# A change to a kernel

A Trainium2 kernel in raw Bass. Each change is traced through the code before it is run; then its result is given, and at the end why.

## The inputs

From the reference program:

~~~python
kernel_name = 'mk_adaln_d1_jaxref_r4_92e646'
~~~

The reference program's inputs, by name, type and shape:

~~~text
L0_attn_x: float32 [4, 2048, 256]
L0_attn_log_tau: float32 [64]
L0_attn_log_dt: float32 []
L0_attn_mix: float32 [256, 64]
L0_attn_D: float32 [256]
L0_attn_norm1_w: float32 [256]
L0_attn_norm1_b: float32 [256]
L0_attn_norm2_w: float32 [256]
L0_attn_norm2_b: float32 [256]
L0_attn_fc1_w: float32 [1024, 256]
L0_attn_fc1_b: float32 [1024]
L0_attn_fc2_w: float32 [256, 1024]
L0_attn_fc2_b: float32 [256]
L0_ffn_weight: float32 [256, 256]
L0_ffn_aux_weight1: float32 [256, 256]
L0_ffn_aux_weight2: float32 [256, 256]
L0_ffn_bias: float32 [256]
L0_c: float32 [4, 256]
L0_wmod: float32 [256, 1536]
~~~

## The kernel

This version passes the check below. Parts that the changes do not touch are left out, as marked.

~~~python
from contextlib import ExitStack
import concourse.bass as bass
from concourse import mybir
F32 = mybir.dt.float32
F32R = mybir.dt.float32r
ALU = mybir.AluOpType
ACT = mybir.ActivationFunctionType
P = 128
BANK = 512
EPS = 1e-5
GATE_MIN = 0.25
LOG1P_TERMS = 9
FC2_LAG = 3
HID_RING = 4
SLOT_CHANS = 16
SLOTS = 2
def adaln_block(nc, x, log_tau, log_dt, mix, D, n1w, n1b, n2w, n2b, fc1_w, fc1_b, fc2_w, fc2_b,
                w0, w1, w2, fbias, cond, wmod, out):
    B, T, C = x.shape
    N = mix.shape[1]
    HID = fc1_w.shape[0]
    G = T // P
    KB = C // P
    MB = HID // P
    HALF = P // 2
    TILES = G * B
    NMOD = wmod.shape[1] // C
    MOD_BANKS = NMOD * C // BANK
    SA, CA, GA, SB, CB, GB, GAB2 = range(NMOD + 1)
    BANK_CHANS = BANK // TILES
    CONV_BANKS = C // BANK_CHANS
    assert N == HALF and B * C == 2 * BANK and KB == 2 and G % 4 == 0 and 2 * HALF == P
    top = slice(0, HALF)
    bot = slice(HALF, P)
    with ExitStack() as ctx:
        def tile(stack, name, shape, dt=F32, side="left"):
            return stack.enter_context(nc.sbuf_tensor(name, shape, dt, side=side))
        def sem(name):
            return ctx.enter_context(nc.semaphore(name))
# ... lines 40 to 44 left out
        fb_t = tile(ctx, "fb_t", [P, C])
        ident = tile(ctx, "ident", [P, P])
        n2w_c = tile(ctx, "n2w_c", [P, KB])
        n2b_c = tile(ctx, "n2b_c", [P, KB])
# ... lines 49 to 55 left out
        rstd = tile(ctx, "rstd", [P, 2, 2, B])
# ... lines 57 to 71 left out
        times = tile(setup, "times", [P, 4, P])
        decay = tile(setup, "decay", [P, 3, P])
        ones = tile(setup, "ones", [P, P])
        f_first = tile(setup, "f_first", [HALF, P])
        gk = tile(setup, "gk", [HALF, 2, G + 1])
        modr = tile(setup, "modr", [B, NMOD + 1, C])
        gtmp = tile(setup, "gtmp", [B, 2, 2, C])
        b2r = tile(setup, "b2r", [B, C])
        mixb = tile(setup, "mixb", [P, C])
        f_all = tile(setup, "f_all", [P, G, P])
        wn = tile(setup, "wn", [P, 3, KB, C])
        wT = tile(setup, "wT", [P, 2, KB, C])
        m12 = tile(setup, "m12", [P, KB, C])
        wf = tile(setup, "wf", [P, KB, C])
        setup.close()
        conv = ExitStack()
        zh = tile(conv, "zh", [P, G, B, C])
        toep = tile(conv, "toep", [P, SLOTS, SLOT_CHANS, HALF])
        early = ExitStack()
        z = tile(early, "z", [P, 2, B, C], side="right")
        a_t = tile(early, "a_t", [P, B, C], side="right")
        sa_t = tile(early, "sa_t", [P, B, C], side="right")
        st = tile(early, "st", [P, 2, B, C], side="right")
        ym = tile(early, "ym", [P, 2, B, C], side="right")
        mixw = tile(early, "mixw", [P, C], side="right")
        w_z = tile(early, "w_z", [P, P], side="right")
        e_y = tile(early, "e_y", [P, P], side="right")
        d_g = tile(early, "d_g", [HALF, 1], side="right")
        kpad = tile(early, "kpad", [P, KB, P - 1], side="right")
        early.close()
        fc1_hi = tile(ctx, "fc1_hi", [P, KB, HID], F32R, side="right")
        fc1_lo = tile(ctx, "fc1_lo", [P, KB, HID], F32R, side="right")
        fc2_hi = tile(ctx, "fc2_hi", [P, MB, C], F32R, side="right")
        fc2_lo = tile(ctx, "fc2_lo", [P, MB, C], F32R, side="right")
        raw = ExitStack()
        w_raw = tile(raw, "w_raw", [P, 2, BANK], side="right")
        raw.close()
        conv.close()
        xr = tile(ctx, "xr", [P, 2, B, C])
        s1 = tile(ctx, "s1", [P, B, C])
        zn = tile(ctx, "zn", [P, B, C])
        zf = tile(ctx, "zf", [P, B, C])
        tb = tile(ctx, "tb", [P, B, C])
        gT = tile(ctx, "gT", [P, KB, BANK])
        g_hi = tile(ctx, "g_hi", [P, KB, BANK], F32R)
        g_lo = tile(ctx, "g_lo", [P, KB, BANK], F32R)
# ... lines 118 to 123 left out
        ps = ctx.enter_context(nc.psum_tensor("ps", [P, 8, BANK], F32))
        acc, f1, tr, fo = (ps[:, 2 * i:2 * i + 2, :] for i in range(4))
        def by_batch(pair):
            return pair.rearrange("p a n -> p (a n)").rearrange("p (b c) -> p b c", c=C)
        mod_d = nc.dram_tensor("mod_d", (B, NMOD + 1, C), F32, kind="Internal").ap()
        toep_d = nc.dram_tensor("toep_d", (HALF, C, HALF), F32, kind="Internal").ap()
# ... lines 130 to 140 left out
        mod_mm, mod_step, mod_copied, mod_a_rows, mod_rows = (sem("mod_mm"), sem("mod_step"), sem("mod_copied"),
                                                              sem("mod_a_rows"), sem("mod_rows"))
        wmod_a_in, mod_a_out = sem("wmod_a_in"), sem("mod_a_out")
        decay_done, mix_tr, mix_step, wz_tr, wz_done, dg_done = (sem("decay_done"), sem("mix_tr"), sem("mix_step"),
                                                                 sem("wz_tr"), sem("wz_done"), sem("dg_done"))
        k_mm, k_step, k_ready = sem("k_mm"), sem("k_step"), sem("k_ready")
        f_step, sums_done, f_ready, p_mm, p_done = sem("f_step"), sem("sums_done"), sem("f_ready"), sem("p_mm"), sem("p_done")
        ffn_tr, ffn_trd, ffn_mm, m12_done, wf_done, wf_split = (sem("ffn_tr"), sem("ffn_trd"), sem("ffn_mm"), sem("m12_done"),
                                                                sem("wf_done"), sem("wf_split"))
        bn_both, parts_both, mv_both, ve_both, rstd_both, nmr_both = (
            sem("bn_both"), sem("parts_both"), sem("mv_both"), sem("ve_both"), sem("rstd_both"), sem("nmr_both"))
        bn_done = [sem("bn_x1"), sem("bn_x2")]
        parts_done = [sem("parts_x1"), sem("parts_x2")]
        mv_done = [sem("mv_x1"), sem("mv_x2")]
        ve_done = [sem("ve_x1"), sem("ve_x2")]
        rstd_done = [sem("rstd_x1"), sem("rstd_x2")]
        nmr_done = [sem("nmr_x1"), sem("nmr_x2")]
        z_done, za_done, h_done, zh_done = sem("z_done"), sem("za_done"), sem("h_done"), sem("zh_done")
        z_mm, st_done, carried, y_mul, y_mm, y_added = sem("z_mm"), sem("st_done"), sem("carried"), sem("y_mul"), sem("y_mm"), sem("y_added")
        conv_mm, conv_added, p_added = sem("conv_mm"), sem("conv_added"), sem("p_added")
        wt_tr, wt_hi, wt_lo = sem("wt_tr"), sem("wt_hi"), sem("wt_lo")
        zn_done, zn_tr, gT_done, g_split = sem("zn_done"), sem("zn_tr"), sem("gT_done"), sem("g_split")
        fc1_mm, gelu_done, hid_split, fc2_mm = sem("fc1_mm"), sem("gelu_done"), sem("hid_split"), sem("fc2_mm")
        g_hi_done, hid_hi_done, f_hi_done = sem("g_hi_done"), sem("hid_hi_done"), sem("f_hi_done")
        s1_done, s2_done, xg_done, x2_done = sem("s1_done"), sem("s2_done"), sem("xg_done"), sem("x2_done")
        zf_done, zf_tr, fT_done, f_split, f_mm = sem("zf_done"), sem("zf_tr"), sem("fT_done"), sem("f_split"), sem("f_mm")
        fb_done, tanh_done, gated, out_done = sem("fb_done"), sem("tanh_done"), sem("gated"), sem("out_done")
        def live(k):
            return not isinstance(k, int) or 0 <= k < G
        def after(k):
            return not isinstance(k, int) or k >= 0
        def sweep(eng, step, first, last, full_from, full_to):
            for t in range(first, full_from):
                step(t, t % 2)
            with eng.Fori(full_from // 2, (full_to + 1) // 2) as pair:
                for par in range(2):
                    step(pair * 2 + par, par)
            for t in range(full_to + 1, last + 1):
                step(t, t % 2)
        def kinds(t):
            return slice(0 if live(t + 2) else 1, 2 if live(t) else 1)
        FIRST_STEPS = dict(first=2, last=G + 2, full_from=4, full_to=G - 3)
        STEPS = dict(first=-1, last=G + 1, full_from=2, full_to=G - 3)
        def pieces(k):
            return enumerate([slice(0, B // 2), slice(B // 2, B)] if isinstance(k, int) and k == G - 1 else [slice(0, B)])
        def latest(i):
            return isinstance(i, int) and i == G
        def tb_of(k):
            return zn if isinstance(k, int) and k == G - 1 else tb
        def by_parts(n):
            return [slice(0, 1), slice(1, G)] if n == CONV_BANKS - 1 else [slice(0, G)]
        LAST_PIECE = 1
        def group(t, k):
            return t[:, k, :, :] if isinstance(k, int) else t[:, bass.ds(k, 1), :, :].rearrange("p o b c -> p (o b) c")
        def dram_group(t, k):
            return t[k, :, :, :] if isinstance(k, int) else t[bass.ds(k, 1), :, :, :].rearrange("o p b c -> (o p) b c")
        def conv_chans(n):
            return slice(n * BANK_CHANS, (n + 1) * BANK_CHANS)
        CONV_RING = (6, 7, 0, 1, 2, 3)
        def conv_bank(n):
            return ps[:, CONV_RING[n % len(CONV_RING)], :]
        def zfT_block(group_, k, b):
            if isinstance(group_, int) and group_ == G - 1:
                piece, place = b // (B // 2), k * (B // 2) + b % (B // 2)
                return tr[:, piece, place * P:(place + 1) * P]
            return fo[:, k, b * P:(b + 1) * P]
        def z_bank(par):
            return by_batch((acc, tr)[par])
        def over_batches(t):
            return t.unsqueeze(1).to_broadcast([P, B, C])
        def column(v):
            return v.rearrange("(k p) -> p k", p=P)
        def spread(v, parts):
            return v.unsqueeze(0).to_broadcast([parts, v.shape[0]])
        POOL_TABLES = 14
        N_SP = LOG1P_TERMS + 9
        FC1_BANKS = KB * HID // BANK
        WEIGHT_BANKS = FC1_BANKS + MB * C // BANK
        assert 2 * WEIGHT_BANKS + 4 <= CONV_BANKS
        def weight_bank_at(n):
            return n // 2 - 2 if n % 2 and 1 < n // 2 <= WEIGHT_BANKS + 1 else None
        block = ctx.enter_context(nc.Block())
        def weight_banks(fc1, fc2):
            banks = [fc1[:, k, q * BANK:(q + 1) * BANK] for k in range(KB) for q in range(HID // BANK)]
            return banks + [fc2[:, 2 * q:2 * q + 2, :].rearrange("p m c -> p (m c)") for q in range(MB // 2)]
        @block.sync
        def _(sp):
            def load_x(k, par):
                if not isinstance(k, int):
                    sp.wait_ge(x_in[par], (k - par) * 8)
                elif k >= 2:
                    sp.wait_ge(x_in[par], k // 2 * 16)
                sp.dma_start(group(h, k), dram_group(x_g, k)).then_inc(x_in[par], 16)
            with nc.allow_non_contiguous_dma(reason="columns of a few hundred words, once"):
                w = wmod.rearrange("(k p) n -> p k n", p=P)
# ... lines 236 to 244 left out
                sp.dma_start(dcol[:, 1, :], column(n1w)).then_inc(norm1_in, 16)
                sp.dma_start(drow[HALF:HALF + 1, :], spread(D, 1)).then_inc(norm1_in, 16)
            for i, w in enumerate((w0, w1, w2)):
                sp.dma_start(wn[:, i, :, :], w.rearrange("(k p) n -> p k n", p=P)).then_inc(ffn_in, 16)
            load_x(2, 0)
            load_x(3, 1)
            def columns():
                sp.dma_start(b2r[:, :], spread(fc2_b, B)).then_inc(b2_in, 16)
                sp.dma_start(fb_t[:, :], spread(fbias, P)).then_inc(columns_in, 16)
                with nc.allow_non_contiguous_dma(reason="columns of a few hundred words, once"):
                    sp.dma_start(n2w_c[:, :], column(n2w)).then_inc(columns_in, 16)
                    sp.dma_start(n2b_c[:, :], column(n2b)).then_inc(columns_in, 16)
                    sp.dma_start(fc1b_c[:, :], column(fc1_b)).then_inc(columns_in, 16)
            def rows(q, t, s):
                src = bass.AP(tensor=mod_d.tensor, offset=q * C, ap=[[0, P], [(NMOD + 1) * C, B], [1, C]])
                sp.dma_start(t[:, :, :], src).then_inc(s, 16)
# ... lines 261 to 278 left out
            def store_toep(k):
                row = kpad[:, k, :]
                src = bass.AP(tensor=row.tensor, offset=row.offset + HALF - 1, ap=[row.ap[0], [-1, HALF], [1, HALF]])
                sp.dma_start(toep_d[:, k * P:(k + 1) * P, :].rearrange("s c t -> c s t"), src).then_inc(k_out, 16)
# ... lines 283 to 291 left out
            def load_toep(slot):
                ring = slot % SLOTS
                for half in range(2):
                    src = toep_d[:, slot * SLOT_CHANS:(slot + 1) * SLOT_CHANS, :]
                    sp.dma_start(toep[half * HALF:(half + 1) * HALF, ring, :, :], src).then_inc(toep_in[ring], 16)
            sp.wait_ge(k_out, 16 * KB)
            sp.wait_ge(wf_split, 1)
            sp.wait_ge(p_done, G // B)
            for slot in range(SLOTS):
                load_toep(slot)
            sp.wait_ge(y_added, G)
            def load_weights(q):
                if q >= 2:
                    sp.wait_ge(wt_tr, q - 1)
                if q < FC1_BANKS:
                    k, m = q // (MB // 4), q % (MB // 4) * 4
                    src = fc1_w.rearrange("(m p) c -> p m c", p=P)[:, m:m + 4, k * P:(k + 1) * P]
                    dst = w_raw[:, q % 2, :].rearrange("p (m c) -> p m c", m=4)
                else:
                    m = (q - FC1_BANKS) * 2
                    src = fc2_w.rearrange("(k p) n -> p k n", p=P)[:, :, m * P:(m + 2) * P]
                    dst = w_raw[:, q % 2, :].rearrange("p (k n) -> p k n", k=KB)
                sp.dma_start(dst, src).then_inc(fc_in[q % 2], 16)
            for q in range(2):
                load_weights(q)
            for n in range(CONV_BANKS):
# ... lines 318 to 321 left out
                q = weight_bank_at(n)
                if q is not None and q + 2 < WEIGHT_BANKS:
                    load_weights(q + 2)
            def step(i, par):
                if live(i - 2):
                    for p, bs in pieces(i - 2):
                        sp.wait_ge(out_done, i - 1 + p)
                        sp.dma_start(dram_group(out_g, i - 2)[:, bs, :], tb_of(i - 2)[:, bs, :]).then_inc(stored, 16)
                if live(i):
                    if isinstance(i, int) and i == 0:
                        sp.wait_ge(conv_added, CONV_BANKS)
                    sp.dma_start(xr[:, par, :, :], dram_group(x_g, i)).then_inc(xr_in[par], 16)
# ... lines 334 to 336 left out
        def _(pool):
            steps = [0]
            def alone(ins):
                steps[0] += 1
                ins.then_inc(tables_set, 1)
                pool.wait_ge(tables_set, steps[0])
            def count(t, pattern, base):
                alone(pool.iota(t, pattern=pattern, base=base, channel_multiplier=0, allow_small_or_imprecise_dtypes=True))
            alone(pool.memset(ones[:, :], 1.0))
            pool.affine_select(out=ident[:, :], in_=ones[:, :], compare_op=ALU.is_equal, fill=0.0, base=0,
                               pattern=[[-1, P]], channel_multiplier=1).then_inc(ident_set, 1)
            pool.wait_ge(ident_set, 1)
            alone(pool.memset(mhalf[:, :, :], -0.5))
            count(times[:, 0, :], [[1, P]], 0)
            count(times[:, 3, 0:G], [[P, G]], 0)
            count(times[top, 1, :], [[-1, P]], P - 1)
            count(times[bot, 1, 0:HALF], [[-1, HALF]], HALF - 1)
            count(times[top, 2, :], [[1, P]], 1)
            count(times[bot, 2, HALF:P], [[1, HALF]], 1)
            alone(pool.memset(decay[bot, 1, HALF:P], 0.0))
            alone(pool.memset(e_y[bot, 0:HALF], 0.0))
            alone(pool.memset(kpad[:, :, :], 0.0))
            alone(pool.memset(f_all[bot, :, :], 1.0))
            alone(pool.memset(st[top, 0, :, :], 0.0))
            alone(pool.memset(gk[:, :, :], 0.0))
            assert steps[0] == POOL_TABLES
            def step(t, par):
                first = isinstance(t, int) and t == -1
                def modulate():
                    if first:
                        pool.wait_ge(a_in, 32)
                    pool.wait_ge(z_done, t + 2)
                    pool.tensor_tensor(z[:, 1 - par, :, :], z[:, 1 - par, :, :], a_t[:, :, :], ALU.mult).then_inc(za_done, 1)
                if live(t + 1) and not first:
                    modulate()
                if live(t + 2) or live(t):
                    pool.wait_ge(ve_both, t + 3)
                    pool.tensor_tensor(rstd[:, par, kinds(t), :], ve[:, kinds(t), :], mhalf[:, kinds(t), :], ALU.pow) \
                        .then_inc(rstd_both, 1)
                if first:
                    modulate()
                if live(t + 1):
                    pool.wait_ge(za_done, t + 2)
                    pool.tensor_tensor(group(h, t + 1), z[:, 1 - par, :, :], sa_t[:, :, :], ALU.add).then_inc(h_done, 1)
            for t in range(-2, FIRST_STEPS["first"]):
                step(t, t % 2)
            sweep(pool, step, **FIRST_STEPS)
            def rsqrt(which, n, par, bs=slice(0, B)):
                pool.wait_ge(ve_done[which], n)
                pool.tensor_tensor(rstd[:, par, which, bs], ve[:, which, bs], mhalf[:, which, bs], ALU.pow) \
                    .then_inc(rstd_done[which], 1)
            pool.wait_ge(p_done, G // B)
            for n in range(CONV_BANKS):
                for part, gs in enumerate(by_parts(n)):
                    hc = h[:, gs, :, conv_chans(n)]
                    pc = p_tab[:, gs, conv_chans(n)].unsqueeze(2).to_broadcast([P, gs.stop - gs.start, B, BANK_CHANS])
                    pool.wait_ge(conv_added, n + 1 + part)
                    pool.tensor_tensor(hc, hc, pc, ALU.add).then_inc(p_added, 1)
            pool.wait_ge(gates_in, 48)
            def main(i, par):
                if live(i - 1):
                    pool.wait_ge(xg_done, i)
                    for p, bs in pieces(i - 1):
                        pool.wait_ge(s2_done, i + p)
                        pool.tensor_tensor(xr[:, 1 - par, bs, :], s1[:, bs, :], xr[:, 1 - par, bs, :], ALU.add).then_inc(x2_done, 1)
                if latest(i):
                    for p, bs in pieces(i - 1):
                        rsqrt(1, i + p, 1 - par, bs)
                if live(i - 2):
                    for p, bs in pieces(i - 2):
                        pool.wait_ge(tanh_done, i - 1 + p)
                        pool.tensor_tensor(tb_of(i - 2)[:, bs, :], tb_of(i - 2)[:, bs, :], gb_t[:, bs, :], ALU.mult).then_inc(gated, 1)
                if live(i - 1) and not latest(i):
                    rsqrt(1, i, 1 - par)
                if live(i + 1):
                    rsqrt(0, i + 2, 1 - par)
                if live(i):
# ... lines 414 to 417 left out
                    else:
                        pool.wait_ge(xr_in[1], i * 8 + 8)
                    pool.tensor_tensor(xr[:, par, :, :], xr[:, par, :, :], gab2_t[:, :, :], ALU.add).then_inc(xg_done, 1)
            sweep(pool, main, **STEPS)
        @block.scalar
        def _(act):
            with nc.allow_non_contiguous_dma(reason="columns of a few hundred words, once"):
                for k in range(KB):
                    act.dma_start(condT[:, k, :], cond[:, k * P:(k + 1) * P].rearrange("b p -> p b")).then_inc(cond_in, 16)
                act.dma_start(logs[top, 0:1], log_tau.unsqueeze(1)).then_inc(logs_in, 16)
                act.dma_start(logs[bot, 0:1], log_tau.unsqueeze(1)).then_inc(logs_in, 16)
                act.dma_start(logs[:, 1:2], bass.AP(tensor=log_dt.tensor, offset=0, ap=[[0, P], [1, 1]])).then_inc(logs_in, 16)
            act.wait_ge(cond_in, 16 * KB)
# ... lines 431 to 433 left out
            act.wait_ge(sp_step, N_SP)
            act.wait_ge(tables_set, POOL_TABLES)
            act.activation(decay[:, 0, :], times[:, 0, :], ACT.Exp, scale=nega[:, 0:1])
            act.activation(decay[top, 1, :], times[top, 1, :], ACT.Exp, scale=nega[top, 0:1])
            act.activation(decay[bot, 1, 0:HALF], times[bot, 1, 0:HALF], ACT.Exp, scale=nega[bot, 0:1])
            act.activation(decay[:, 2, 0:G], times[:, 3, 0:G], ACT.Exp, scale=nega[:, 0:1])
            act.activation(e_y[top, :], times[top, 2, :], ACT.Exp, scale=nega[top, 0:1])
            act.activation(e_y[bot, HALF:P], times[bot, 2, HALF:P], ACT.Exp, scale=nega[bot, 0:1]).then_inc(decay_done, 1)
            def normed(out_of, in_of, which, par, done, bs=slice(0, B)):
                for b in range(bs.start, bs.stop):
                    last = act.activation(out_of[:, b, :], in_of[:, b, :], ACT.Identity,
                                          bias=nmr[:, par, which, b:b + 1], scale=rstd[:, par, which, b:b + 1])
                last.then_inc(done, 1)
            def z_of(k, par):
                act.wait_ge(nmr_both, k + 1)
                if after(k - 2):
                    act.wait_ge(h_done, k - 1)
                normed(z[:, par, :, :], group(h, k), 0, par, z_done)
            def half_states_of(k, par):
                act.wait_ge(z_mm, k + 1)
                if after(k - 2):
                    act.wait_ge(y_mul, k - 1)
                act.copy(st[bot, par, :, :], z_bank(par)[bot, :, :]).then_inc(st_done, 1)
            def zh_of(k, par):
                act.wait_ge(nmr_both, k + 3)
                normed(group(zh, k), group(h, k), 1, par, zh_done)
            def step(t, par):
                if live(t - 2):
                    half_states_of(t - 2, par)
                if live(t + 2):
                    z_of(t + 2, par)
                if live(t):
                    zh_of(t, par)
            def times_table(r):
                act.wait_ge(p_mm, r + 1)
                act.copy(p_tab[:, r * B:(r + 1) * B, :], by_batch((fo, f1)[r % 2])).then_inc(p_done, 1)
            step(-2, 0)
            act.wait_ge(ffn_tr, 1)
            act.copy(wT[:, :, :, :].rearrange("p a k c -> p a (k c)"), fo).then_inc(ffn_trd, 1)
            step(-1, 1)
            act.wait_ge(sums_done, 1)
            act.wait_ge(tables_set, POOL_TABLES)
            for g in range(G):
                last = act.activation(f_all[top, g, :], f_first[:, :], ACT.Identity,
                                      bias=gk[:, 1, g:g + 1], scale=decay[top, 2, g:g + 1])
            last.then_inc(f_ready, 1)
            act.wait_ge(ffn_mm, 1)
            act.copy(m12[:, :, :].rearrange("p k c -> p (k c)"), f1[:, 0, :]).then_inc(m12_done, 1)
            act.wait_ge(mod_mm, 2)
            step(0, 0)
            act.wait_ge(ffn_mm, 2)
            act.copy(wf[:, :, :].rearrange("p k c -> p (k c)"), f1[:, 1, :]).then_inc(wf_done, 1)
            times_table(0)
            times_table(1)
# ... lines 488 to 494 left out
            sweep(act, step, **FIRST_STEPS)
            act.wait_ge(y_added, G)
            for q, dst in enumerate(weight_banks(fc1_hi, fc2_hi)):
                act.wait_ge(wt_tr, q + 1)
                act.copy(dst, tr[:, q % 2, :]).then_inc(wt_hi, 1)
            act.wait_ge(conv_added, CONV_BANKS)
            def main(i, par):
                def gelu(m):
                    act.wait_ge(fc1_mm, i * MB + m + 1)
                    if m >= 2 or after(i - 1):
                        act.wait_ge(hid_split, i * MB + m - 1)
                    act.activation(gel[:, m % 2, :], f1[:, m % 2, :], ACT.Gelu, bias=fc1b_c[:, m:m + 1]).then_inc(gelu_done, 1)
                def channel_modulated(k, bs=slice(0, B)):
                    for b in range(bs.start, bs.stop):
                        last = act.activation(fT[:, k, b * P:(b + 1) * P], zfT_block(i - 1, k, b), ACT.Identity,
                                              bias=sb_c[:, k, b:b + 1], scale=cb_c[:, k, b:b + 1])
                    last.then_inc(fT_done, 1)
                if live(i):
                    gelu(0)
                def tanh():
                    for p, bs in pieces(i - 2):
                        act.wait_ge(fb_done, i - 1 + p)
                        act.activation(tb_of(i - 2)[:, bs, :], tb_of(i - 2)[:, bs, :], ACT.Tanh).then_inc(tanh_done, 1)
                if live(i - 2) and not latest(i):
                    tanh()
                if live(i):
# ... lines 521 to 560 left out
        def _(v):
            v.wait_ge(cond_exp, 1)
            v.tensor_scalar(sil[:, 0, :, :], sil[:, 0, :, :], 1.0, None, ALU.add).then_inc(sil_step, 1)
            v.wait_ge(sil_step, 1)
            v.reciprocal(sil[:, 1, :, :], sil[:, 0, :, :]).then_inc(sil_step, 1)
            v.wait_ge(sil_step, 2)
            v.tensor_tensor(sil[:, 0, :, :], sil[:, 1, :, :], condT[:, :, :], ALU.mult).then_inc(sil_step, 1)
            done = [0]
            def chain(ins):
                done[0] += 1
                ins.then_inc(sp_step, 1)
                v.wait_ge(sp_step, done[0])
# ... lines 573 to 583 left out
            chain(v.scalar_tensor_tensor(q, q, 1.0, s, ALU.add, ALU.mult))
            chain(v.tensor_scalar(pos, logs[:, :], 0.0, None, ALU.max))
            chain(v.scalar_tensor_tensor(q, q, 2.0, pos, ALU.mult, ALU.add))
            chain(v.scalar_tensor_tensor(nega[:, 0:1], q[:, 0:1], -1.0, q[:, 1:2], ALU.mult, ALU.mult))
            steps = [0]
            def mod(ins):
                steps[0] += 1
                ins.then_inc(mod_step, 1)
                v.wait_ge(mod_step, steps[0])
            def mod_bank(i, r):
                return v.tensor_copy(modr[:, 2 * i:2 * i + 2, :].rearrange("b a c -> b (a c)"), r)
            v.wait_ge(mod_mm, 1)
            mod(mod_bank(0, acc[0:B, 0, :]))
            v.tensor_scalar(modr[:, CA, :], modr[:, CA, :], 1.0, None, ALU.add).then_inc(mod_a_rows, 1)
            v.wait_ge(mod_mm, 2)
            mod_bank(1, acc[0:B, 1, :])
            mod_bank(2, f1[0:B, 0, :]).then_inc(mod_copied, 1)
            def gate_rows():
                v.wait_ge(mod_copied, 1)
                v.tensor_scalar(modr[:, CB, :], modr[:, CB, :], 1.0, None, ALU.add)
                gates = modr[:, GA:GB + 1:GB - GA, :]
                sign, size = gtmp[:, 0, :, :], gtmp[:, 1, :, :]
                v.tensor_scalar(sign, gates, 0.0, 2.0, ALU.is_ge, ALU.mult)
                mod(v.scalar_tensor_tensor(size, gates, -1.0, gates, ALU.mult, ALU.max))
                mod(v.tensor_scalar(size, size, GATE_MIN, None, ALU.max))
                mod(v.scalar_tensor_tensor(gates, sign, -1.0, size, ALU.add, ALU.mult))
                v.wait_ge(b2_in, 16)
                v.tensor_tensor(modr[:, GAB2, :], modr[:, GA, :], b2r[:, :], ALU.mult).then_inc(mod_rows, 1)
            def aggregate(which, bn_sem, parts_sem, mv_sem, ve_sem, n, bs=slice(0, B)):
                _, m0, s0, _, m1, s1_ = (bn[:, which, bs, i] for i in range(6))
                both, apart, spread_ = (mv[:, i, which, bs] for i in range(3))
                v.wait_ge(bn_sem, n)
                v.tensor_tensor(both, m0, m1, ALU.add)
                v.tensor_tensor(apart, m0, m1, ALU.subtract)
                v.scalar_tensor_tensor(spread_, s0, C * EPS, s1_, ALU.add, ALU.add).then_inc(parts_sem, 1)
                v.wait_ge(parts_sem, n)
                v.scalar_tensor_tensor(apart, apart, 0.25, apart, ALU.mult, ALU.mult).then_inc(mv_sem, 1)
                v.wait_ge(mv_sem, n)
                v.scalar_tensor_tensor(ve[:, which, bs], spread_, 1.0 / C, apart, ALU.mult, ALU.add).then_inc(ve_sem, 1)
            def bn_of(src, which, bs=slice(0, B)):
                for b in range(bs.start, bs.stop):
                    last = v.bn_stats(bn[:, which, b, :], src[:, b, :])
                return last
            def step(t, par):
                if live(t + 2):
                    if isinstance(t, int):
                        v.wait_ge(x_in[par], 16 * ((t + 2) // 2 + 1))
                    elif par == 0:
                        v.wait_ge(x_in[0], t * 8 + 32)
                    else:
                        v.wait_ge(x_in[1], t * 8 + 24)
                    last = bn_of(group(h, t + 2), 0)
                if live(t):
                    v.wait_ge(h_done, t + 1)
                    last = bn_of(group(h, t), 1)
                if live(t + 2) or live(t):
                    last.then_inc(bn_both, 1)
                    aggregate(kinds(t), bn_both, parts_both, mv_both, ve_both, t + 3)
                if live(t - 2):
                    v.wait_ge(z_mm, t - 1)
                    if after(t - 3):
                        v.wait_ge(carried, t - 2)
                        v.wait_ge(y_mul, t - 2)
                    v.scalar_tensor_tensor(st[top, 1 - par, :, :], st[top, par, :, :], d_g[:, 0:1], z_bank(par)[top, :, :],
                                           ALU.mult, ALU.add).then_inc(carried, 1)
                if live(t - 3):
                    v.wait_ge(y_mm, t - 2)
                    v.tensor_tensor(group(h, t - 3), group(h, t - 3), by_batch(f1), ALU.add).then_inc(y_added, 1)
                if live(t + 2) or live(t):
                    v.wait_ge(rstd_both, t + 3)
                    v.scalar_tensor_tensor(nmr[:, par, kinds(t), :], mv[:, 0, kinds(t), :], -0.5, rstd[:, par, kinds(t), :],
                                           ALU.mult, ALU.mult).then_inc(nmr_both, 1)
                if live(t - 2):
                    v.wait_ge(st_done, t - 1)
                    if after(t - 4):
                        v.wait_ge(y_mm, t - 3)
                    v.tensor_tensor(ym[:, par, :, :], st[:, par, :, :], over_batches(mixw[:, :]), ALU.mult) \
                        .then_inc(y_mul, 1)
            v.wait_ge(decay_done, 1)
            v.tensor_tensor_scan(f_first[:, :], ones[top, :], decay[top, 0, :], 0.0, ALU.mult, ALU.add).then_inc(f_step, 1)
            v.wait_ge(f_step, 1)
            v.tensor_scalar(gk[:, 0, 0:G], decay[top, 2, 0:G], f_first[:, P - 1:P], None, ALU.mult).then_inc(f_step, 1)
            v.wait_ge(f_step, 2)
            v.tensor_tensor_scan(gk[:, 1, 1:G + 1], ones[top, 0:G], gk[:, 0, 0:G], 0.0, ALU.mult, ALU.add).then_inc(sums_done, 1)
            step(-2, 0)
            step(-1, 1)
            v.wait_ge(mix_tr, 1)
            v.wait_ge(norm1_in, 80)
            mixps = f1[:, 1, 0:C]
            v.tensor_tensor(mixw[:, :], mixps, n1w_t[:, :], ALU.mult)
            v.tensor_tensor(mixb[top, :], mixps[top, :], n1b_t[top, :], ALU.mult)
            v.tensor_tensor(mixb[HALF:HALF + 1, :], drow[HALF:HALF + 1, :], n1b_t[HALF:HALF + 1, :], ALU.mult).then_inc(mix_step, 1)
            v.wait_ge(wz_tr, 1)
            v.tensor_copy(w_z[:, :], tr[:, 0, 0:P]).then_inc(wz_done, 1)
            v.wait_ge(decay_done, 1)
            v.wait_ge(ident_set, 1)
            v.tensor_copy(d_g[:, :], decay[top, 2, 1:2]).then_inc(dg_done, 1)
            v.tensor_tensor(dcol[:, 0, :], dcol[:, 0, :], dcol[:, 1, :], ALU.mult).then_inc(k_step, 1)
            v.wait_ge(k_mm, 1)
            v.tensor_copy(kpad[:, :, HALF - 1:P - 1], tr[:, 1, 0:P].rearrange("p (k d) -> p k d", k=KB)).then_inc(k_step, 1)
            v.wait_ge(k_step, 2)
            v.tensor_tensor(kpad[:, :, HALF - 1], kpad[:, :, HALF - 1], dcol[:, 0, :], ALU.add).then_inc(k_ready, 1)
            step(0, 0)
            gate_rows()
            step(1, 1)
            v.wait_ge(wf_done, 1)
            v.tensor_copy(wf_hi[:, :, :], wf[:, :, :]).then_inc(f_step, 1)
            v.wait_ge(f_step, 3)
            v.tensor_tensor(wf_lo[:, :, :], wf[:, :, :], wf_hi[:, :, :].bitcast(F32), ALU.subtract).then_inc(wf_split, 1)
            sweep(v, step, **FIRST_STEPS)
            def statistics(src, which, n, bs=slice(0, B)):
                bn_of(src, which, bs).then_inc(bn_done[which], 1)
                aggregate(which, bn_done[which], parts_done[which], mv_done[which], ve_done[which], n, bs)
            def shift(which, n, par, bs=slice(0, B)):
                v.wait_ge(rstd_done[which], n)
                v.scalar_tensor_tensor(nmr[:, par, which, bs], mv[:, 0, which, bs], -0.5, rstd[:, par, which, bs],
                                       ALU.mult, ALU.mult).then_inc(nmr_done[which], 1)
            def low_part(lo, whole, hi, done):
                v.tensor_tensor(lo, whole, hi.bitcast(F32), ALU.subtract).then_inc(done, 1)
            lows = weight_banks(fc1_lo, fc2_lo)
            highs = weight_banks(fc1_hi, fc2_hi)
            v.wait_ge(y_added, G)
            for n in range(CONV_BANKS):
                v.wait_ge(conv_mm, n + 1)
                for gs in by_parts(n):
                    hc = h[:, gs, :, conv_chans(n)].rearrange("p g b c -> p (g b) c")
                    bank = conv_bank(n).rearrange("p (c t) -> p t c", t=TILES)[:, gs.start * B:gs.stop * B, :]
                    v.tensor_tensor(hc, hc, bank, ALU.add).then_inc(conv_added, 1)
                q = weight_bank_at(n)
                if q is not None:
                    v.wait_ge(wt_hi, q + 1)
                    low_part(lows[q], tr[:, q % 2, :], highs[q], wt_lo)
            def main(i, par):
                def split_hidden(m):
                    ring = m % HID_RING
                    v.wait_ge(gelu_done, i * MB + m + 1)
                    if m >= HID_RING or after(i - 1):
                        v.wait_ge(fc2_mm, i * MB + m + 1 - HID_RING)
                    v.tensor_copy(hid_hi[:, ring, :], gel[:, m % 2, :]).then_inc(hid_hi_done, 1)
                    v.wait_ge(hid_hi_done, i * MB + m + 1)
                    low_part(hid_lo[:, ring, :], gel[:, m % 2, :], hid_hi[:, ring, :], hid_split)
                def biased():
                    if after(i - 3) and not (isinstance(i, int) and i == G + 1):
                        v.wait_ge(stored, 16 * (i - 2))
                    for p, bs in pieces(i - 2):
                        v.wait_ge(f_mm, i - 1 + p)
                        v.tensor_tensor(tb_of(i - 2)[:, bs, :], by_batch(fo)[:, bs, :], over_batches(fb_t[:, :])[:, bs, :], ALU.add) \
                            .then_inc(fb_done, 1)
                def output():
                    for p, bs in pieces(i - 2):
                        v.wait_ge(gated, i - 1 + p)
                        v.tensor_tensor(tb_of(i - 2)[:, bs, :], tb_of(i - 2)[:, bs, :], xr[:, par, bs, :], ALU.add) \
                            .then_inc(out_done, 1)
                if live(i - 1):
# ... lines 738 to 740 left out
                    for p, bs in pieces(i - 1):
                        v.tensor_tensor(s1[:, bs, :], by_batch(acc)[:, bs, :], group(h, i - 1)[:, bs, :], ALU.add).then_inc(s1_done, 1)
                        v.wait_ge(s1_done, i + p)
                        v.tensor_tensor(s1[:, bs, :], s1[:, bs, :], ga_t[:, bs, :], ALU.mult).then_inc(s2_done, 1)
                if live(i - 2) and not latest(i):
                    biased()
# ... lines 747 to 784 left out
                if live(i + 1):
                    v.wait_ge(gT_done, i + 2)
                    if after(i):
                        v.wait_ge(fc1_mm, (i + 1) * MB)
                    v.tensor_copy(g_hi[:, :, :], gT[:, :, :]).then_inc(g_hi_done, 1)
# ... lines 790 to 795 left out
        def _(pe):
            def mm(o, lhs, rhs, start, stop):
                return pe.matmul(o, lhs, rhs, start=start, stop=stop)
            pe.wait_ge(sil_step, 3)
            for i, bank in enumerate((acc[0:B, 0, :], acc[0:B, 1, :], f1[0:B, 0, :])):
                pe.wait_ge(wmod_in if i else wmod_a_in, 16)
                for k in range(KB):
                    last = mm(bank, sil[:, 0, k, :], wm[:, k, i * BANK:(i + 1) * BANK], k == 0, k == KB - 1)
                if i != 1:
                    last.then_inc(mod_mm, 1)
            pe.wait_ge(ident_set, 1)
            pe.wait_ge(mix_in, 32)
            for k in range(KB):
                last = pe.transpose(f1[:, 1, k * P:(k + 1) * P], mixn[:, k, :, :].rearrange("p a n -> p (a n)"), ident[:, :])
            last.then_inc(mix_tr, 1)
            pe.wait_ge(decay_done, 1)
            pe.transpose(tr[:, 0, 0:P], decay[:, 1, :], ident[:, :]).then_inc(wz_tr, 1)
            pe.wait_ge(ffn_in, 48)
            for i in range(2):
                for kc in range(KB):
                    for kd in range(KB):
                        last = pe.transpose(fo[:, i, kd * C + kc * P:kd * C + (kc + 1) * P],
                                            wn[:, i, kc, kd * P:(kd + 1) * P], ident[:, :])
            last.then_inc(ffn_tr, 1)
            pe.wait_ge(mix_step, 1)
            for k in range(KB):
                last = mm(tr[:, 1, k * HALF:(k + 1) * HALF], mixw[top, k * P:(k + 1) * P], decay[top, 0, 0:HALF], True, True)
            last.then_inc(k_mm, 1)
            pe.wait_ge(ffn_trd, 1)
            pe.wait_ge(mod_copied, 1)
            pe.wait_ge(mix_step, 1)
            for i, rhs in ((1, wn[:, 2, :, :]), (0, m12[:, :, :])):
                if i == 0:
                    pe.wait_ge(m12_done, 1)
                for r in range(KB):
                    for k in range(KB):
                        last = mm(f1[:, 1 - i, r * C:(r + 1) * C], wT[:, i, k, r * P:(r + 1) * P], rhs[:, k, :], k == 0, k == KB - 1)
                last.then_inc(ffn_mm, 1)
            def times_table(r):
                if r >= 2:
                    pe.wait_ge(p_done, r - 1)
                for b in range(B):
                    last = mm(by_batch((fo, f1)[r % 2])[:, b, :], f_all[0:HALF + 1, r * B + b, :], mixb[0:HALF + 1, :], True, True)
                last.then_inc(p_mm, 1)
            def states_of(k, par):
                pe.wait_ge(zh_done, k + 1)
                if after(k - 2):
                    pe.wait_ge(st_done, k - 1)
                    pe.wait_ge(carried, k - 1)
                for b in range(B):
                    last = mm(z_bank(par)[:, b, :], w_z[:, :], group(zh, k)[:, b, :], True, True)
                last.then_inc(z_mm, 1)
            def y_of(k, par):
                pe.wait_ge(y_mul, k + 1)
                if after(k - 1):
                    pe.wait_ge(y_added, k)
                else:
                    pe.wait_ge(p_done, G // B)
                for b in range(B):
                    last = mm(by_batch(f1)[:, b, :], e_y[:, :], ym[:, par, b, :], True, True)
                last.then_inc(y_mm, 1)
            def step(t, par):
                if live(t - 2):
                    y_of(t - 2, par)
                if live(t):
                    states_of(t, par)
            pe.wait_ge(f_ready, 1)
            for r in range(G // B):
                if r == 1:
                    pe.wait_ge(wf_done, 1)
                times_table(r)
            pe.wait_ge(k_ready, 1)
            step(0, 0)
            step(1, 1)
            sweep(pe, step, **dict(FIRST_STEPS, last=G))
            def transpose_weights(q):
                pe.wait_ge(fc_in[q % 2], 16 * (q // 2 + 1))
                if q >= 2:
                    pe.wait_ge(wt_lo, q - 1)
                for j in range(4):
                    to = j if q < FC1_BANKS else j % 2 * 2 + j // 2
                    last = pe.transpose(tr[:, q % 2, to * P:(to + 1) * P], w_raw[:, q % 2, j * P:(j + 1) * P], ident[:, :])
                last.then_inc(wt_tr, 1)
            def convolve(n):
                if n >= len(CONV_RING):
                    pe.wait_ge(conv_added, n + 1 - len(CONV_RING))
                for c in range(n * BANK_CHANS, (n + 1) * BANK_CHANS):
                    ring, place = c // SLOT_CHANS % SLOTS, c % SLOT_CHANS
                    if place == 0:
                        pe.wait_ge(toep_in[ring], 32 * (c // SLOT_CHANS // SLOTS + 1))
                    col = c % BANK_CHANS * TILES
                    for half in (top, bot):
                        last = mm(conv_bank(n)[half, col:col + TILES], toep[half, ring, place, :],
                                  zh[half, :, :, c].rearrange("p g b -> p (g b)"), True, True)
                last.then_inc(conv_mm, 1)
            convolve(0)
            convolve(1)
            y_of(G - 1, (G - 1) % 2)
            for n in range(2, CONV_BANKS):
                if n == 4:
                    pe.wait_ge(y_added, G)
                convolve(n)
                if weight_bank_at(n) is not None:
                    transpose_weights(weight_bank_at(n))
            def transposes(dst, src, ready, n, done, bs=slice(0, B)):
                pe.wait_ge(ready, n)
                for k in range(KB):
                    for b in range(bs.start, bs.stop):
                        last = pe.transpose(dst(k, b), src[:, b, k * P:(k + 1) * P], ident[:, :])
                last.then_inc(done, 1)
            def main(i, par):
                def fc1(m):
                    if m == 0:
                        pe.wait_ge(g_split, i + 1)
                    if m >= 2 or after(i - 1):
                        pe.wait_ge(gelu_done, i * MB + m - 1)
                    terms = [(w, g, k) for k in range(KB) for w, g in ((fc1_hi, g_hi), (fc1_hi, g_lo), (fc1_lo, g_hi))]
                    for n, (w, g, k) in enumerate(terms):
                        last = mm(f1[:, m % 2, :], w[:, k, m * P:(m + 1) * P], g[:, k, :], n == 0, n == len(terms) - 1)
                    last.then_inc(fc1_mm, 1)
                def fc2(m):
                    ring = m % HID_RING
                    pe.wait_ge(hid_split, i * MB + m + 1)
                    if m == 0 and after(i - 1):
                        pe.wait_ge(s1_done, i)
                    for b in range(B):
                        for n, (w, g) in enumerate(((fc2_hi, hid_hi), (fc2_lo, hid_hi), (fc2_hi, hid_lo))):
                            last = pe.matmul(by_batch(acc)[:, b, :], g[:, ring, b * P:(b + 1) * P], w[:, m, :],
                                             start=m == 0 and n == 0 and b % 2 == 0, stop=m == MB - 1 and n == 2,
                                             skip_group_check=True)
                    last.then_inc(fc2_mm, 1)
                if live(i):
# ... lines 928 to 960 left out
_INS = ["L0_attn_x", "L0_attn_log_tau", "L0_attn_log_dt", "L0_attn_mix", "L0_attn_D", "L0_attn_norm1_w", "L0_attn_norm1_b",
        "L0_attn_norm2_w", "L0_attn_norm2_b", "L0_attn_fc1_w", "L0_attn_fc1_b", "L0_attn_fc2_w", "L0_attn_fc2_b",
        "L0_ffn_weight", "L0_ffn_aux_weight1", "L0_ffn_aux_weight2", "L0_ffn_bias", "L0_c", "L0_wmod"]
def kernel(**inputs):
# ... lines 965 to 970 left out
    for name in _INS:
# ... lines 972 to 975 left out
        args.append(nc.dram_tensor(f"in_{name}_dram", a.shape, _mybir.dt.from_np(a.dtype), kind="ExternalInput").ap())
    shape = inputs["L0_attn_x"].shape
    args.append(nc.dram_tensor("out_0_dram", shape, _mybir.dt.float32, kind="ExternalOutput").ap())
# ... lines 979 to 982 left out
~~~

## The check

Each version is built for the chip and then run in the instruction-level simulator with its race detector on. The run must end, and the outputs must be finite and agree with the reference within bounds. A version can fail by a data race, a semaphore race, a deadlock, NaN or inf, wrong values, a read of memory that it has not written, or a refusal by the build. The simulator fills memory that was never written with NaN and refuses most reads of bytes that still belong to an earlier tile. The race detector takes semaphore waits and drains, with what follows from them, as order. Queue order serves between TensorE's matmuls and transposes, except in the row-tile case below; on another engine it does not order a compute instruction's write after an earlier compute instruction's read, whatever the distance. It also counts as data races, when nothing orders them, two engines on one PSUM bank and 32-partition quadrant, reads included; two matmuls from different row tiles of one tiling mode into one bank and quadrant; and two Pool instructions in which different Q7 cores both read or both write the same 16 partitions, the cores being counted from each operand's start partition. A wait on an engine's compute instruction covers its earlier compute instructions. Most reads of SBUF or PSUM bytes last written under another tensor's name are refused, padding included.

## Change 1, to the kernel above

~~~diff
--- before.py
+++ after.py
@@ -96,7 +96,7 @@
         mixw = tile(early, "mixw", [P, C], side="right")
         w_z = tile(early, "w_z", [P, P], side="right")
         e_y = tile(early, "e_y", [P, P], side="right")
-        d_g = tile(early, "d_g", [HALF, 1], side="right")
+        d_g = tile(early, "d_g", [HALF, P], side="right")
         kpad = tile(early, "kpad", [P, KB, P - 1], side="right")
         early.close()
         fc1_hi = tile(ctx, "fc1_hi", [P, KB, HID], F32R, side="right")
@@ -156,7 +156,7 @@
         rstd_done = [sem("rstd_x1"), sem("rstd_x2")]
         nmr_done = [sem("nmr_x1"), sem("nmr_x2")]
         z_done, za_done, h_done, zh_done = sem("z_done"), sem("za_done"), sem("h_done"), sem("zh_done")
-        z_mm, st_done, carried, y_mul, y_mm, y_added = sem("z_mm"), sem("st_done"), sem("carried"), sem("y_mul"), sem("y_mm"), sem("y_added")
+        z_mm, st_done, y_mul, y_mm, y_added = sem("z_mm"), sem("st_done"), sem("y_mul"), sem("y_mm"), sem("y_added")
         conv_mm, conv_added, p_added = sem("conv_mm"), sem("conv_added"), sem("p_added")
         wt_tr, wt_hi, wt_lo = sem("wt_tr"), sem("wt_hi"), sem("wt_lo")
         zn_done, zn_tr, gT_done, g_split = sem("zn_done"), sem("zn_tr"), sem("gT_done"), sem("g_split")
@@ -370,6 +370,8 @@
                 if live(t + 1) and not first:
                     modulate()
                 if live(t + 2) or live(t):
+                    if after(t - 2):
+                        pool.wait_ge(zh_done, t - 1)
                     pool.wait_ge(ve_both, t + 3)
                     pool.tensor_tensor(rstd[:, par, kinds(t), :], ve[:, kinds(t), :], mhalf[:, kinds(t), :], ALU.pow) \
                         .then_inc(rstd_both, 1)
@@ -449,19 +451,20 @@
                 if after(k - 2):
                     act.wait_ge(h_done, k - 1)
                 normed(z[:, par, :, :], group(h, k), 0, par, z_done)
-            def half_states_of(k, par):
+            def states_of(k, par):
                 act.wait_ge(z_mm, k + 1)
-                if after(k - 2):
-                    act.wait_ge(y_mul, k - 1)
-                act.copy(st[bot, par, :, :], z_bank(par)[bot, :, :]).then_inc(st_done, 1)
+                if after(k - 1):
+                    act.wait_ge(y_mul, k)
+                act.copy(st[bot, par, :, :], z_bank(par)[bot, :, :])
+                act.copy(st[top, 1 - par, :, :], z_bank(par)[top, :, :]).then_inc(st_done, 1)
             def zh_of(k, par):
                 act.wait_ge(nmr_both, k + 3)
                 normed(group(zh, k), group(h, k), 1, par, zh_done)
             def step(t, par):
-                if live(t - 2):
-                    half_states_of(t - 2, par)
                 if live(t + 2):
                     z_of(t + 2, par)
+                if live(t - 1):
+                    states_of(t - 1, 1 - par)
                 if live(t):
                     zh_of(t, par)
             def times_table(r):
@@ -639,13 +642,6 @@
                 if live(t + 2) or live(t):
                     last.then_inc(bn_both, 1)
                     aggregate(kinds(t), bn_both, parts_both, mv_both, ve_both, t + 3)
-                if live(t - 2):
-                    v.wait_ge(z_mm, t - 1)
-                    if after(t - 3):
-                        v.wait_ge(carried, t - 2)
-                        v.wait_ge(y_mul, t - 2)
-                    v.scalar_tensor_tensor(st[top, 1 - par, :, :], st[top, par, :, :], d_g[:, 0:1], z_bank(par)[top, :, :],
-                                           ALU.mult, ALU.add).then_inc(carried, 1)
                 if live(t - 3):
                     v.wait_ge(y_mm, t - 2)
                     v.tensor_tensor(group(h, t - 3), group(h, t - 3), by_batch(f1), ALU.add).then_inc(y_added, 1)
@@ -677,7 +673,7 @@
             v.tensor_copy(w_z[:, :], tr[:, 0, 0:P]).then_inc(wz_done, 1)
             v.wait_ge(decay_done, 1)
             v.wait_ge(ident_set, 1)
-            v.tensor_copy(d_g[:, :], decay[top, 2, 1:2]).then_inc(dg_done, 1)
+            v.tensor_scalar(d_g[:, :], ident[top, :], decay[top, 2, 1:2], None, ALU.mult).then_inc(dg_done, 1)
             v.tensor_tensor(dcol[:, 0, :], dcol[:, 0, :], dcol[:, 1, :], ALU.mult).then_inc(k_step, 1)
             v.wait_ge(k_mm, 1)
             v.tensor_copy(kpad[:, :, HALF - 1:P - 1], tr[:, 1, 0:P].rearrange("p (k d) -> p k d", k=KB)).then_inc(k_step, 1)
@@ -839,11 +835,13 @@
                 last.then_inc(p_mm, 1)
             def states_of(k, par):
                 pe.wait_ge(zh_done, k + 1)
-                if after(k - 2):
-                    pe.wait_ge(st_done, k - 1)
-                    pe.wait_ge(carried, k - 1)
+                more = after(k - 1)
+                if more:
+                    pe.wait_ge(st_done, k)
                 for b in range(B):
-                    last = mm(z_bank(par)[:, b, :], w_z[:, :], group(zh, k)[:, b, :], True, True)
+                    last = mm(z_bank(par)[:, b, :], w_z[:, :], group(zh, k)[:, b, :], True, not more)
+                    if more:
+                        last = mm(z_bank(par)[:, b, :], d_g[:, :], st[top, par, b, :], False, True)
                 last.then_inc(z_mm, 1)
             def y_of(k, par):
                 pe.wait_ge(y_mul, k + 1)
@@ -865,6 +863,7 @@
                     pe.wait_ge(wf_done, 1)
                 times_table(r)
             pe.wait_ge(k_ready, 1)
+            pe.wait_ge(dg_done, 1)
             step(0, 0)
             step(1, 1)
             sweep(pe, step, **dict(FIRST_STEPS, last=G))
~~~

### Trace

1. Hunks in order.
   - `d_g` grows from `[HALF, 1]` to `[HALF, P]` in the right-side `early` stack.
   - Semaphore `carried` is dropped.
   - Pool `step` gains a `zh_done >= t-1` wait ahead of the `rstd` write.
   - Scalar: `half_states_of` becomes `states_of`, which also copies the top half into `st[top, 1 - par]`. It now runs for t-1, after `z_of` and before `zh_of`.
   - Vector: the carry instruction goes, with its waits on `z_mm`, `carried` and `y_mul`.
   - Vector: `d_g` becomes `ident[top]` times the decay.
   - PE: `states_of` adds a second, accumulating matmul from `d_g` and `st[top, par]`, and waits `st_done >= k`.
   - PE waits `dg_done` before `step(0, 0)`.

2. Sizes. B*C = 1024 and `mod_bank` puts two rows in each bank, so C = 256 and B = 4. Traced with G = 16: 64 tiles, 8 channels a bank, 32 conv banks, 4 times tables. The call that fixes G is left out.

3. Space. The early stack goes from 8192+4096+4096+8192+8192+1024+512+512+4+1016 = 35836 to 36344 bytes. With HID = 1024, the later right-side set is 4*8192 + 4096 = 36864 bytes, beside the same `conv` tensors. The right-side peak therefore does not rise. `d_g` and `kpad` now lie under the first half of `w_raw`. That is loaded after `sp.wait_ge(y_added, G)`, which follows every PE read of `d_g`; `kpad` was read out before `k_out`. Each bank of `w_raw` is filled whole before its transposes.

4. Is the new `d_g` legal and written in time? `tensor_scalar` reads `ident[top, :]` (after `ident_set`) and a `[64,1]` pointer scalar `decay[top, 2, 1:2]` (after `decay_done`), all in SBUF from partition 0. It writes all 64x128 elements. `pe.wait_ge(dg_done, 1)` precedes the first use.

5. Arithmetic. The lhsT is `[64,128]`, the rhs `st[top, par, b, :]` is `[64,256]`, and the output is `[128,256]`. Columns 64..127 of `d_g` are zero, so the lower half gains only zeros. The upper half becomes W z_k + d S_k, which the removed instruction computed. At k=0 `more` is false and S_0 is zero, so nothing is lost.

6. Do the accumulation flags break a neighbour in the same bank? Batches 0 and 1 share a bank. Batch 0 issues start, then accumulate; only then does batch 1's start clear the bank's bits. The Trainium skill's PSUM page says `first_mm` clears bits and not data, and that open groups are the danger. Batch 0 is already finished.

7. Row tiles. The first matmul contracts over 128 rows and the second over 64 rows from partition 0. These are not different row tiles of one tiling mode: the modes differ, and the smaller one lies inside the full array. The tensor-engine page of the Trainium skill says MATMULs start and complete in program order. The detector's treatment of this mixed pair is not shown and remains a small residue.

8. Buffers of `st`. Act for k waits `z_mm >= k+1` and, from k=1, `y_mul >= k`. At k=1 it writes `st[bot,1]` and `st[top,0]`; `y_mul >= 1` means `ym` for 0 has read `st[:,0]`. At k=8 it writes `st[bot,0]`, last read by `ym` of 6, and `st[top,1]`, last read by `ym` of 7 and PE's k=7. `y_mul >= 8` and `z_mm >= 9` cover both. At k=15 the values are 15 and 16. The Pool zero of `st[top,0]` precedes Act's `tables_set` wait, so Vector's `st_done >= 1` inherits it.

9. Vector's reader: `ym` for k waits `st_done >= k+1`. That covers the bottom from `states_of(k)` and the top from `states_of(k-1)`, including the first copy, which has no increment of its own but is earlier on Act. PE at k reads `st[top, par]`, written at k-1, under `st_done >= k`.

10. PSUM. PE rewrites `z_bank(par)` at k; its last reader was Act at k-2, and `st_done >= k` covers it. In the conv phase `convolve(2)` takes bank 0, last read for k=14: PE's k=15 waited `st_done >= 15`. Weight transposes into `tr` begin at n=5, after the `y_added` wait at n=4. For k=1, `tr` was last read by Vector before `k_ready`.

11. What did the removed Vector waits protect? `z_mm >= t-1` also implied `zh_done >= t-1`, which kept `nmr[:, par]` from being overwritten while Act read it for t-2. Vector now writes `nmr` after `rstd_both >= t+3`, which Pool increments after `zh_done >= t-1`. Act's `z_of(t)` is earlier than `zh_of(t-2)`, so it is covered too. At t=0 and 1 the new wait is absent, but `modulate` waits `z_done` 2 and 3 before the `rstd` write, covering `z_of(0)` and `z_of(1)`. The same chain protects `rstd`.

12. Other Vector reuse. `mv` is overwritten after a `bn_both` wait issued later than the `nmr` read. `ve` is ordered by `rstd_both`. `ym` still waits `y_mm`. `h` is updated under `y_mm`, which descends from `zh_done`.

13. Can the new order on Act deadlock? At step t Act needs `nmr_both` t+3 (Vector step t, before `ym`), `z_mm` t (PE step t-1) and `y_mul` t-1 (Vector step t). That `ym` needs `st_done` t-1, from Act step t-1, while Pool's `zh_done` t-1 is from Act step t-2. PE step t needs `y_mul` t-1, then `zh_done` t+1 and `st_done` t, both from Act step t. For t=8 these are 11, 8, 7, 7, 7, 9 and 8. All edges go backwards or down the step.

14. Start. Act's `step(1, 1)` lies in left-out lines and now waits `z_mm >= 1`, after PE's four times tables. Tables 2 and 3 need `p_done` 1 and 2, printed before those lines; `wf_done` is also earlier. `k_ready` precedes Vector's `step(0, 0)`. No printed cycle appears.

15. End. Act's sweep covers 2,3, then 4..13, then 14..18; `states_of(15)` runs at t=16. Vector's `ym(15)` at t=17 sees `st_done` 16, and PE's late `y_of(15)` follows `convolve(1)`.

16. Weighing. No fault was found. The riskiest access is the rewrite of `nmr` and `rstd` after the Vector waits went; `pool.wait_ge(zh_done, t - 1)` closes it. The forecast is a pass, with a residue for the mixed-height accumulation and the unseen lines.

Verdict before the run: it passes the check (chance of passing: 87 in 100).

### Result

The version passed the check.

## Why change 1 passed

A near version failed with a data race:

~~~text
RaceCondition: Single-core race (core 0)
WRITE(rstd) without proper synchronization with prior op READ(rstd) which is Activation instruction #179, but this WRITE is only synchronized with Activation instructions through #178.
Prior Instruction I-818 : ACT Activation out=[dt.float32@zh_set:R[Activation_tmp_816][[16384, 128], [1, 256]]] in=[dt.float32@h_set:R[Activation_tmp_814][[16384, 128], [1, 256]], dt.float32@nmr_set+12:[[16, 128], [1, 1]], dt.float32@rstd_set+12:[[16, 128], [1, 1]], 0] func=ActivationFunctionType.Identity 
[cut]
~~~

From that version to this one:

~~~diff
--- before.py
+++ after.py
@@ -371,4 +371,6 @@
                     modulate()
                 if live(t + 2) or live(t):
+                    if after(t - 2):
+                        pool.wait_ge(zh_done, t - 1)
                     pool.wait_ge(ve_both, t + 3)
                     pool.tensor_tensor(rstd[:, par, kinds(t), :], ve[:, kinds(t), :], mhalf[:, kinds(t), :], ALU.pow) \
~~~

The easiest break is Pool's rewrite of `rstd` while Act's `zh_of` still reads it.

For most steps `modulate()` closes this. Its `pool.wait_ge(z_done, t + 2)` covers `z_of(t + 1)`, which Act issues a step after `zh_of(t - 2)`. At t = 15, with G = 16 (the message's row of 16384 over 4*256), `live(t + 1)` is false and that wait is gone.

In the passing kernel the order came through Vector's step 14. `st_done >= 13` was incremented by `half_states_of(12)` in Act's step 14, after `zh_of(13)`. The change moves that copy into Act's step 13, just before `zh_of(13)`, so the wait stops one instruction short.

The near message fits. Its read at `rstd_set+12` is `par` 1, kind 1, b = 0, with register addressing, which k = 13 has as the last looped step. The write is "only synchronized with Activation instructions through #178", and the read is #179. Likely #178 is the second `st` copy of `states_of(12)`, and the write is Pool's at t = 15.

`pool.wait_ge(zh_done, t - 1)`, here 14, covers all of `zh_of(13)`. Vector's `nmr` write inherits it through `rstd_both`. The deciding rule comes from the check: a wait on an engine's compute instruction covers its earlier compute instructions, not a later one.

The trace in hindsight. The forecast was right. 

Step 11 decided it, naming the Pool wait as the guard. Its account of what was lost is incomplete. The removed `z_mm` wait stood after the `ve_both` increment in Vector's step, so it did not guard `rstd` at t = 15. The guard there was the `st_done` increment, which the change moved ahead of `zh_of`. The step also did not single out t = 15, where `modulate()` no longer waits.

The pass settles, for the checker, step 7's doubt over the mixed-height accumulation, and shows that step 14's left-out lines hold no deadlock. Steps 2 and 3 guessed G and HID; the message bears out G = 16, and the input list, with `L0_attn_fc1_w` of shape [1024, 256], bears out HID = 1024. The chip was not run.

To carry over. When a change moves an incrementing instruction earlier on its engine, list which later reads its semaphore used to cover, and check the last loop steps, where a conditional wait that covered them may drop out.
